# A change to a kernel

A Trainium2 kernel in raw Bass. Each change is traced through the code before it is run; then its result is given, and at the end why.

## The kernel

This version passes the check below. Parts that the changes do not touch are left out, as marked.

~~~python
from contextlib import ExitStack
import concourse.bass as bass
import numpy as np
from concourse import mybir
F32 = mybir.dt.float32
BF16 = mybir.dt.bfloat16
U8 = mybir.dt.uint8
I32 = mybir.dt.int32
U32 = mybir.dt.uint32
ALU = mybir.AluOpType
ACT = mybir.ActivationFunctionType
AX_X = mybir.AxisListType.X
T, D, G, DC = 64, 128, 6272, 96
P = 128
NC = G // P
KA = DC + 2
H0, DH0 = 4, 32
H1, DH1 = 16, 8
TOPK = 32
NEG = -1e30
FREQ = T + 1
RA = RB = 8
# ... lines 23 to 27 left out
NQ = H1 // SQ
GROUPS = [list(range(g, min(g + 4, NC))) for g in range(0, NC, 4)]
RING = 4
SLICE = 7
NSL = NC // SLICE
BANK = 512
SB0 = [(s, min(BANK, G - s)) for s in range(0, G, BANK)]
TWO_PI = 6.2831850
# ... lines 36 to 41 stand in the diff
BLOB_S = {"a_re": (P, D), "a_im": (P, D), "c_re": (P, D), "c_im": (P, D), "log_dt": (P, D),
          "turn0": (P, 1), "mask_h1": (P, H1)}
BLOB_M = {"film_w": (D, 4 * D), "wvT0": (D, DC), "g_in": (T, D), "b_in": (T, D), "g_out": (T, D), "b_out": (T, D),
          "gate": (P, 1), "sel_t": (P, T), "dft_x": (T, 2 * FREQ),
          "idft": (FREQ, 3 * T), "g_ffn": (D, 1), "b_ffn": (D, 1), "w1": (D, 4 * D), "b1T": (P, 4),
          "w2": (P, 4 * D), "eye_tri": (T, 2 * T), "gw1": (D, 32), "gb1": (32, 1), "gw2": (32, 32), "gb2": (32, 1),
          "u_w": (D, 32), "v_w": (D, 32), "conv": (D, 3), "out_w": (32, D), "iota8": (T, 8)}
BLOB_L = {"rgT": (D, 8), "moe_b1T": (P, 36),
          "wq1": (D, D), "wkT1": (D, KA), "wv1": (KA, D), "bq1": (D, 1), "scale1": (P, 1), "wo1": (P, NQ * D),
          "mask_q": (P, SQ), "sel_r": (P, P), "wk1": (KA, D), "rep_q": (P, KS), "wqT2": (D, D), "wkT2": (D, D), "wvT2": (D, D), "woT2": (D, D),
          "causal": (T, T), "mask_p": (P, 2), "wr": (D, 8), "norm_wT": (D, 8)}
BLOBS = {"blob_a": BLOB_A, "blob_s": BLOB_S, "blob_m": BLOB_M, "blob_l": BLOB_L}
ROWS = {0: {"film_b": 4 * D, "film_1": 4 * D, "out_b": D}, 32: {"moe_b2": 9 * D},
        64: {"e_mask": KA, "b2": D, "d_skip": D, "rb": 8, "bo1": D}}
ROWS_WIDTH = max(sum(t.values()) for t in ROWS.values())
def width(table):
    return sum(c for _, c in table.values())
def offsets(table):
    at, out = 0, {}
    for name, (r, c) in table.items():
        out[name] = (r, at, c)
        at += c
    return out
# ... lines 65 to 77 stand in the diff
q1_ps q1_bd qq1_ps qq1_bf ctx_bf v1_ps v1_sb
max_ps max_used negm1 fix_ps qq_fixed s1_ps p_ready pv_done acc_used z_part zt_ps o_ready y1_ps
qk2_ps q2_sb k2_bd v2_ps v2_bd s2_ps d2_ready p2_ready pT_ps pT_sb o2_ps o2_ready y2_ps
r6_ready h6_sb rt6_ps l6_max l6_exp e6_up_ps e6_gelu e6_gu e6_y_ps out_ready
# ... lines 82 to 85 left out
def perceiver_kernel(nc, dram, out):
    with ExitStack() as ctx:
        def sb(name, shape, dt=F32):
            return ctx.enter_context(nc.sbuf_tensor(name, shape, dt))
        S = {n: ctx.enter_context(nc.semaphore(n)) for n in SEMAPHORES}
        stack_ld = [ctx.enter_context(nc.semaphore(f"stack_ld{i}")) for i in range(2)]
        ld_ctxT = [ctx.enter_context(nc.semaphore(f"ld_ctxT{i}")) for i in range(4)]
        blob = {n: sb(n, [P, width(t)]) for n, t in BLOBS.items()}
        W = {}
        for bn, table in BLOBS.items():
            for n, (r, at, c) in offsets(table).items():
                W[n] = blob[bn][0:r, at:at + c]
# ... lines 98 to 103 left out
        onec = sb("onec", [P, 4 * T])
        one_at = {n: onec[part:part + 1, :] for part, table in ROWS.items() for n in table}
        ctxT = sb("ctxT", [P, G])
        ctxn = sb("ctxn", [P, NC * DC])
        scores = sb("scores", [P, 2 * G])
        late = sb("late", [P, G])
# ... lines 110 to 116 stand in the diff
                 late[:, 0:G // 2].bitcast(BF16)]
        kstack = [t[0:KS, a:a + G // 2].bitcast(BF16) for t, a in ((ctxn, 0), (moe_w1, 0), (ctxT, 0), (ctxT, G // 2))]
        e_gu = scores[:, G:G + 8 * 4 * P]
        e_dn = scores[:, G + 8 * 4 * P:G + 8 * 4 * P + 8 * 2 * D]
        gmask = ctxn[DC:DC + 1, 0:G // 4].bitcast(U8)
        tmask = sb("tmask", [P, 1], U8)
        st = sb("st", [T, 6]); mv = sb("mv", [T, 2]); ve = sb("ve", [T, 1]); rstd = sb("rstd", [T, 1])
        mhalf = sb("mhalf", [P, 1])
        x0 = sb("x0", [T, D]); xin = sb("xin", [T, D]); x0T = sb("x0T", [P, T])
        qq0 = sb("qq0", [KA, H0 * T])
        top = sb("top", [P, 2, TOPK])
# ... lines 128 to 134 stand in the diff
        xt2 = sb("xt2", [T, D]); nt = sb("nt", [T, D])
        nt2 = sb("nt2", [T, D]); x1 = sb("x1", [T, D]); uT = sb("uT", [P, T + 2])
        cumT = sb("cumT", [P, T]); g1 = sb("g1", [32, T]); ub = sb("ub", [32, T]); us = sb("us", [32, T])
        ge2 = sb("ge2", [32, T]); ge3 = sb("ge3", [32, T]); ge4 = sb("ge4", [32, T]); gpre = sb("gpre", [32, T]); rpre = sb("rpre", [T, 8])
# ... lines 139 to 144 left out
        mx = sb("mx", [P, 8, len(SB0)]); nm = sb("nm", [P, 8, 2])
        x4 = sb("x4", [T, D]); n4T = sb("n4T", [P, 2, T])
        q2 = sb("q2", [P, T]); m2 = sb("m2", [T, H1]); s2 = sb("s2", [T, H1])
        i2 = sb("i2", [T, H1]); ooT = sb("ooT", [P, T])
# ... lines 149 to 152 left out
        def carve(region, parts, *shapes):
            at, tiles = 0, []
            for shape in shapes:
                n = int(np.prod(shape))
                t = region[0:parts, at:at + n]
                if len(shape) > 1:
                    names = "abc"[:len(shape)]
                    t = t.rearrange(f"p ({' '.join(names)}) -> p {' '.join(names)}",
                                    **{k: v for k, v in zip(names, shape)})
                tiles.append(t)
                at += n
            assert at <= region.shape[1], (at, region.shape)
# ... lines 165 to 172 stand in the diff
        pre0, hid0, pab = carve(mid, P, (4 * T,), (4 * T,), (4 * D,))
        pa = pab[0:FREQ, 0:2 * D].rearrange("p (c d) -> p c d", c=2)
        pb = pab[0:FREQ, 2 * D:4 * D].rearrange("p (c d) -> p c d", c=2)
        y1 = xm
        pre, = carve(mid, P, (2, BANK))
        hid, krest = carve(probs, P, (9 * 4 * T,), (2, BANK))
        qbd, om = carve(ctxn[:, G // 2:], P, (H1, T), (2, SQ * T))
        qq1b_all, qst_all = carve(moe_w1[:, G // 2:], P, (H1 * T // 2,), (H1 * T // 2,))
        qrest, = carve(mid, P, (H1 * T,))
        qq1b, qst = qq1b_all[0:KA, :].bitcast(BF16), qst_all[0:KS, :].bitcast(BF16)
        o1, z1, zi, o2 = carve(mid, P, (NQ, T), (NQ, T), (NQ, T), (NQ, T))
# ... lines 184 to 195 stand in the diff
        @block.sync
# ... lines 197 to 210 stand in the diff
            sp.wait_ge(S["mask_row"], 4)
# ... lines 212 to 218 stand in the diff
            sp.dma_start(moe_w2, dram["moe_w2"]).then_inc(S["ld_w2"], 16)
            for m in range(H1 // 2):
                j = m // 2
                if m == 0:
                    sp.wait_ge(S["moe_y_ps"], 9)
                    sp.wait_ge(S["k_low"], len(SB0))
                elif m == 2:
                    sp.wait_ge(S["v1_ps"], len(SB0))
                    sp.wait_ge(S["ctx_bf"], 4)
                elif m % 2 == 0:
                    sp.wait_ge(S["s1_ps"], len(GROUPS) * (j - 1))
                slot = kstack[m % 4]
                if m < 4:
                    sp.dma_start(slot[48:64, :], dram["fill"][0:16, :].bitcast(BF16)).then_inc(stack_ld[j % 2], 16)
                    sp.dma_start(slot[SHIFT_ROW:SHIFT_ROW + 1, :], dram["fill"][16:17, :].bitcast(BF16)).then_inc(stack_ld[j % 2], 16)
                for row, kp, _ in STACK:
                    sp.dma_start(slot[row:row + PAIR, :], kpart[kp][PAIR * m:PAIR * (m + 1), :]).then_inc(stack_ld[j % 2], 16)
            sp.wait_ge(stack_ld[0], stack_count(2))
            sp.wait_ge(stack_ld[1], stack_count(3))
            sp.dma_start(e_gu, dram["e_gu"]).then_inc(S["ld_gu"], 16)
            sp.dma_start(e_dn, dram["e_dn"]).then_inc(S["ld_down"], 16)
            sp.wait_ge(S["out_ready"], 1)
            sp.dma_start(out, acc[:, 3, :]).then_inc(S["out_stored"], 16)
            sp.wait_ge(S["out_stored"], 16)
        @block.gpsimd
        def _(pool):
            chain = [0]
            def link(ins):
                chain[0] += 1
                ins.then_inc(S["pool_chain"], 1)
                pool.wait_ge(S["pool_chain"], chain[0])
            def rsqrt(n):
                pool.wait_ge(S["var_ready"], n)
# ... lines 252 to 271 stand in the diff
            tt(sar[:, :], sdt[:, :], W["a_re"], ALU.mult).then_inc(S["s4_theta"], 1)
            link(tt(sth[:, :], sdt[:, :], W["a_im"], ALU.mult))
            link(nc.gpsimd.tensor_scalar(stt_[:, :], sth[:, :], 1.0 / (2.0 * np.pi), 0.0, ALU.mult, ALU.add))
            for l in range(8):
                nc.gpsimd.tensor_scalar(turns[:, l, :], stt_[:, :], float(RB * l), 0.25, ALU.mult, ALU.add)
# ... lines 277 to 282 stand in the diff
            pool.wait_ge(S["s4_z"], 1)
            link(tt(g4[:, 4, :], smore[:, 0, :], smore[:, 1, :], ALU.mult))
            link(tt(g4[:, 5, :], smore[:, 0, :], smore[:, 2, :], ALU.mult))
            link(nc.gpsimd.tensor_scalar(g4[:, 6, :], g4[:, 4, :], 1.0, -1.0, ALU.mult, ALU.add))
            link(tt(g4[:, 7, :], g4[:, 6, :], W["a_re"], ALU.mult))
            link(tt(g4[:, 8, :], g4[:, 5, :], W["a_im"], ALU.mult))
            link(tt(g4[:, 9, :], g4[:, 7, :], g4[:, 8, :], ALU.add))
            link(tt(g4[:, 7, :], g4[:, 5, :], W["a_re"], ALU.mult))
            link(tt(g4[:, 8, :], g4[:, 6, :], W["a_im"], ALU.mult))
            link(tt(g4[:, 10, :], g4[:, 7, :], g4[:, 8, :], ALU.subtract))
            pool.wait_ge(S["s4_gain"], 1)
            link(tt(g4[:, 9, :], g4[:, 9, :], g4[:, 3, :], ALU.mult))
            link(tt(g4[:, 10, :], g4[:, 10, :], g4[:, 3, :], ALU.mult))
            link(tt(g4[:, 11, :], W["c_re"], g4[:, 9, :], ALU.mult))
            link(tt(g4[:, 12, :], W["c_im"], g4[:, 10, :], ALU.mult))
            link(tt(g4[:, 13, :], g4[:, 11, :], g4[:, 12, :], ALU.subtract))
            link(tt(g4[:, 11, :], W["c_re"], g4[:, 10, :], ALU.mult))
            link(tt(g4[:, 12, :], W["c_im"], g4[:, 9, :], ALU.mult))
            link(tt(g4[:, 14, :], g4[:, 11, :], g4[:, 12, :], ALU.add))
            nc.gpsimd.tensor_scalar(g4[0:64, 0, :], g4[0:64, 13, :], 2.0, 0.0, ALU.mult, ALU.add)
            nc.gpsimd.tensor_scalar(g4[64:128, 0, :], g4[64:128, 14, :], -2.0, 0.0, ALU.mult, ALU.add)
            nc.gpsimd.tensor_scalar(g4[0:64, 1, :], g4[0:64, 14, :], -2.0, 0.0, ALU.mult, ALU.add)
            link(nc.gpsimd.tensor_scalar(g4[64:128, 1, :], g4[64:128, 13, :], -2.0, 0.0, ALU.mult, ALU.add))
            pool.wait_ge(S["s4_sin"], 1)
            pool.wait_ge(S["s4_mag"], 1)
            al = g4[:, 0:1, :].to_broadcast([P, 8, D])
            be = g4[:, 1:2, :].to_broadcast([P, 8, D])
# ... lines 310 to 312 left out
            tt(s4p[:, :, :].rearrange("p d l -> p l d"), kint[:, 16:24, :], mags[:, 0:8, :], ALU.mult).then_inc(S["s4_pq"], 1)
            tt(s4q[:, :, :].rearrange("p d l -> p l d"), turns[:, 16:24, :], mags[:, 8:16, :], ALU.mult).then_inc(S["s4_pq"], 1)
            pool.wait_ge(S["ld_m"], 16)
            for j in range(3):
                nc.gpsimd.tensor_scalar(diag[:, j, :], W["ident"], W["conv"][:, j:j + 1], 0.0, ALU.mult, ALU.add)\
                    .then_inc(S["diag_ready"], 1)
            pool.wait_ge(S["topk_final"], 1)
            pool.wait_ge(S["mask_row"], 4)
            for i in range(4):
                a, b = ctx_cuts[i], ctx_cuts[i + 1]
                pool.wait_ge(ld_ctxT[i], 16)
                nc.gpsimd.tensor_scalar(ctx_bf[:, a:b], ctxT[0:KA, a:b], 1.0, 0.0, ALU.mult, ALU.add).then_inc(S["ctx_bf"], 1)
            def key_low(n):
                s, w = SB0[n]
                pool.wait_ge(S["k_mid"], n + 1)
                tt(kpart[2][:, s:s + w], krest[:, n % 2, 0:w], kpart[1][:, s:s + w], ALU.subtract).then_inc(S["k_low"], 1)
            done = 0
            for norm, keys in K_LOW:
                for n in range(done, keys):
                    key_low(n)
                if norm:
                    rsqrt(norm)
                done = keys
            for n in range(7, 11):
                rsqrt(n)
        @block.scalar
        def _(act):
            chain = [0]
            def link(ins):
                chain[0] += 1
                ins.then_inc(S["act_chain"], 1)
                act.wait_ge(S["act_chain"], chain[0])
# ... lines 345 to 350 stand in the diff
                last = A_(mags[:, 8 + l, :], sar[:, :], ACT.Exp, scale=float(l))
            link(A_(smore[:, 0, :], sar[:, :], ACT.Exp))
            last.then_inc(S["s4_mag"], 1)
            def evac_scores(n):
# ... lines 355 to 366 stand in the diff
                A_(ztop[:, k, :], top[:, k, :], ACT.Exp, bias=negm0[:, k:k + 1], accum_out=z0[:, k:k + 1])\
# ... lines 368 to 378 stand in the diff
                    if s >= 2:
                        act.wait_ge(S["slice_used"], s - 1)
                    slot = (s % 2) * 2 + k
# ... lines 382 to 391 stand in the diff
                s, w = SB0[n]
                act.wait_ge(S["k_ps"], n + 1)
                A_(kpart[0][:, s:s + w], A[:, n % 4, 0:w], ACT.Copy).then_inc(S["k_hi"], 1)
            def key_mid(n):
                s, w = SB0[n]
                act.wait_ge(S["k_rest"], n + 1)
                A_(kpart[1][:, s:s + w], krest[:, n % 2, 0:w], ACT.Copy).then_inc(S["k_mid"], 1)
# ... lines 399 to 406 left out
            A_(hid0[:, :], pre0[:, :], ACT.Gelu).then_inc(S["gelu0_ready"], 1)
# ... lines 408 to 410 left out
            A_(ge2[:, :], gpre[:, :], ACT.Exp, scale=-1.0).then_inc(S["g2_exp"], 1)
            keys_at("gla")
            act.wait_ge(S["route_pre"], 1)
            A_(rex[:, :], rpre[:, :], ACT.Exp, scale=-1.0).then_inc(S["route_exp"], 1)
            keys_at("moe")
            key_mid(len(SB0) - 1)
            for p in range(5):
                act.wait_ge(S["moe_pre"], p + 1)
                w = BANK if p < 4 else 256
                A_(hid[:, p * BANK:p * BANK + w], pre[:, p % 2, 0:w], ACT.Gelu).then_inc(S["moe_gelu"], 1)
            for b in range(V_GAP):
                act.wait_ge(S["v1_ps"], b + 1)
                A_(v1[:, 4 * b * D:(4 * b + 4) * D], B[b % 2][:, :], ACT.Copy).then_inc(S["v1_sb"], 1)
            act.wait_ge(S["qst_ps"], 1)
            A_(qst[:, :], A[0:KS, 2:4, :].rearrange("p a b -> p (a b)"), ACT.Copy).then_inc(S["qst_hi"], 1)
            act.wait_ge(S["qst_rest"], 1)
            A_(qst[64:KS, :], qrest[64:KS, :], ACT.Copy).then_inc(S["qst_mid"], 1)
            for b in range(V_GAP, 13):
                act.wait_ge(S["v1_ps"], b + 1)
                n = min(4, NC - 4 * b)
                A_(v1[:, 4 * b * D:(4 * b + n) * D], B[b % 2][:, 0:n * D], ACT.Copy).then_inc(S["v1_sb"], 1)
# ... lines 432 to 443 left out
            A_(p2[:, :, :], d2[:, :, :], ACT.Exp).then_inc(S["p2_ready"], 1)
            act.wait_ge(S["l6_max"], 1)
            A_(ex6[:, :], B[3][0:T, 0:8], ACT.Exp, bias=nm6[:, :], accum_out=z6[:, :]).then_inc(S["l6_exp"], 1)
            for p in range(4):
                act.wait_ge(S["e6_up_ps"], p + 1)
                src = A[:, p, :].rearrange("p (e u f t) -> p e u f t", e=2, u=2, f=2)[:, :, 0, :, :]
                A_(gl6[:, 2 * p:2 * p + 2, :, :], src, ACT.Gelu).then_inc(S["e6_gelu"], 1)
        @block.vector
        def _(dve):
# ... lines 453 to 455 left out
            def link(ins):
                chain[0] += 1
                ins.then_inc(S["vec_chain"], 1)
                dve.wait_ge(S["vec_chain"], chain[0])
            def layernorm(dst, src, signal=None, meanwhile=None):
                link(V.bn_stats(st[:, :], src))
                link(V.bn_aggr(mv[:, :], st[:, :]))
                V.tensor_scalar_add(ve[:, :], mv[:, 1:2], EPS_LN).then_inc(S["var_ready"], 1)
# ... lines 464 to 466 left out
                dve.wait_ge(S["rstd_ready"], norm[0])
# ... lines 468 to 481 left out
            V.tensor_tensor(q0bd[:, :].rearrange("p (h t) -> p h t", h=H0),
                            B[0][:, T:2 * T].unsqueeze(1).to_broadcast([P, H0, T]),
                            W["mask_h0"].unsqueeze(2).to_broadcast([P, H0, T]), ALU.mult).then_inc(S["q0_bd"], 1)
            dve.wait_ge(S["qq0_ps"], 1)
            V.tensor_copy(qq0[:, :], B[1][0:KA, 0:H0 * T]).then_inc(S["qq0_sb"], 1)
            layernorm(xin[:, :], x0[:, :])
            def chunk_max(n):
                k, (s, w) = n // len(SB0), SB0[n % len(SB0)]
                dve.wait_ge(S["scores_evac"], n + 1)
                for i in range(w // P):
                    c = s // P + i
                    last = V.max(cand[:, k, 8 * c:8 * c + 8], scores[:, k * G + c * P:k * G + (c + 1) * P])
                last.then_inc(S["scores_max"], 1)
            def top32(k):
                dve.wait_ge(S["scores_max"], len(SB0) * (k + 1))
                for r in range(TOPK // 8):
                    src = cand if r == 0 else cwork
                    link(V.max(top[:, k, 8 * r:8 * r + 8], src[:, k, :]))
                    if r < TOPK // 8 - 1:
                        link(V.match_replace(cwork[:, k, :], top[:, k, 8 * r:8 * r + 8], src[:, k, :], -3e38))
                tau = top[:, k, TOPK - 1:TOPK]
                V.tensor_scalar(negm0[:, k:k + 1], top[:, k, 0:1], -1.0, None, ALU.mult).then_inc(S["cand_ready"], 1)
                link(V.tensor_scalar(ge[:, :], cand[:, k, :], tau, None, ALU.is_ge))
                link(V.tensor_reduce(cnt[:, 2 * k:2 * k + 1], ge[:, :], AX_X, ALU.add))
                link(V.tensor_reduce(cnt[:, 2 * k + 1:2 * k + 2],
                                     ge[:, :].rearrange("p (c e) -> p c e", e=8)[:, :, 7], AX_X, ALU.add))
# ... lines 508 to 514 stand in the diff
                    link(V.tensor_scalar(g4[:, 14, :], stt_[:, :], 1.0, 0.25, ALU.mult, ALU.add))
                    link(V.tensor_scalar(g4[:, 13, :], g4[:, 14, :], ROUND, ROUND, ALU.add, ALU.subtract))
                    link(V.tensor_scalar(g4[:, 12, :], stt_[:, :], ROUND, ROUND, ALU.add, ALU.subtract))
                    link(V.tensor_tensor(smore[:, 3, :], g4[:, 14, :], g4[:, 13, :], ALU.subtract))
                    V.tensor_tensor(smore[:, 4, :], stt_[:, :], g4[:, 12, :], ALU.subtract).then_inc(S["s4_cs"], 1)
                    dve.wait_ge(S["s4_inv"], 1)
                    V.reciprocal(g4[:, 3, :], g4[:, 2, :]).then_inc(S["s4_gain"], 1)
            top32(0)
# ... lines 523 to 538 stand in the diff
            need_exact = dve.value_load(flag[0:1, 0:1], min_val=0, max_val=1)
            with dve.If(need_exact > 0):
                step = [0]
                def slow(ins):
# ... lines 543 to 548 stand in the diff
                        src = tile if r == 0 else late[:, :]
                        slow(V.max(top[:, k, 8 * r:8 * r + 8], src))
                        slow(V.match_replace(late[:, :], top[:, k, 8 * r:8 * r + 8], src, -3e38))
                    slow(V.tensor_scalar(late[:, :], late[:, :], -2e38, -1e36, ALU.is_gt, ALU.mult))
                    slow(V.tensor_tensor(tile, tile, late[:, :], ALU.add))
            V.tensor_scalar(negm0[:, :], top[:, :, 0], -1.0, None, ALU.mult).then_inc(S["topk_final"], 1)
            dve.wait_ge(S["topk_final"], 1)
            V.tensor_scalar(rz0[:, :], top[:, :, 0], -1.0, None, ALU.mult).then_inc(S["negm0"], 2)
            dve.wait_ge(S["ld_tmask"], 16)
# ... lines 558 to 574 stand in the diff
                    dve.wait_ge(S["ld_rows"], 16 * len(ROWS))
                    V.scalar_tensor_tensor(W["film_1"], W["film_b"], W["gate"][0:1, :], W["film_1"],
                                           ALU.mult, ALU.add).then_inc(S["film_row"], 1)
                    link(V.tensor_tensor(xin[:, :], xin[:, :], W["g_in"], ALU.mult))
                    link(V.tensor_tensor(xin[:, :], xin[:, :], W["b_in"], ALU.add))
            def key_rest(place):
                for n in range(*K_AT[place]):
                    s, w = SB0[n]
                    dve.wait_ge(S["k_hi"], n + 1)
                    if n >= 2:
# ... lines 585 to 592 stand in the diff
            link(V.tensor_tensor(sh[:, :], x0[:, :], B[1][0:T, 3 * D:4 * D], ALU.add))
            key_rest("film")
            dve.wait_ge(S["xf_ps"], 1)
            xf = B[2][0:FREQ, 0:2 * D].rearrange("p (c d) -> p c d", c=2)
            dve.wait_ge(S["kf_sb"], 1)
            V.tensor_tensor(pa[:, :, :], xf, kf[:, 0:1, :].to_broadcast([FREQ, 2, D]), ALU.mult)
            V.tensor_tensor(pb[:, :, :], xf, kf[:, 1:2, :].to_broadcast([FREQ, 2, D]), ALU.mult).then_inc(S["prod_ready"], 1)
            key_rest("xf")
            dve.wait_ge(S["y_ps"], 1)
# ... lines 602 to 608 left out
            dve.wait_ge(S["up0_ps"], 1)
            V.tensor_tensor(pre0[:, :].rearrange("p (c t) -> p c t", c=4), B[3][:, 0:4 * T].rearrange("p (c t) -> p c t", c=4),
                            W["b1T"].unsqueeze(2).to_broadcast([P, 4, T]), ALU.add).then_inc(S["pre0_ready"], 1)
# ... lines 612 to 688 left out
            V.tensor_tensor(qbd[:, :, :], q1[:, :].unsqueeze(1).to_broadcast([P, H1, T]),
                            W["mask_h1"].unsqueeze(2).to_broadcast([P, H1, T]), ALU.mult).then_inc(S["q1_bd"], 1)
            dve.wait_ge(S["qq1_ps"], 2)
            V.tensor_copy(qq1b[:, :], A[0:KA, 0:2, :].rearrange("p a b -> p (a b)")).then_inc(S["qq1_bf"], 1)
# ... lines 693 to 700 left out
            def shift_quad(j):
                dve.wait_ge(S["max_used"], 2 * len(SB0) * (j + 1))
# ... lines 703 to 716 left out
            for j in range(NQ):
# ... lines 718 to 721 left out
                dve.wait_ge(S["pv_done"], len(GROUPS) * (j + 1))
                for i in range(2):
                    V.tensor_tensor(om[:, i, :].rearrange("p (h t) -> p h t", h=SQ),
                                    B[i][:, 0:SQ * T].rearrange("p (h t) -> p h t", h=SQ),
                                    W["mask_q"].unsqueeze(2).to_broadcast([P, SQ, T]), ALU.mult).then_inc(S["acc_used"], 1)
# ... lines 727 to 741 left out
            V.tensor_tensor(kbd[:, :, :], B[3][:, T:2 * T].unsqueeze(1).to_broadcast([P, H1, T]),
                            W["mask_h1"].unsqueeze(2).to_broadcast([P, H1, T]), ALU.mult).then_inc(S["k2_bd"], 1)
            dve.wait_ge(S["v2_ps"], 1)
            V.tensor_tensor(vbd[:, :, :, :], B[0][:, 0:D].rearrange("p (q h c) -> p q h c", h=2, c=8),
                            W["mask_p"].unsqueeze(1).unsqueeze(3).to_broadcast([P, 8, 2, 8]), ALU.mult).then_inc(S["v2_bd"], 1)
# ... lines 747 to 755 left out
            V.tensor_copy(pT[:, :, :], A[:, 2, :].rearrange("p (q t) -> p q t", q=8)).then_inc(S["pT_sb"], 1)
            dve.wait_ge(S["o2_ps"], 1)
            V.tensor_tensor(oo[:, :].rearrange("p (h c) -> p h c", c=8), B[1][0:T, 0:D].rearrange("p (h c) -> p h c", c=8),
                            i2[:, :].unsqueeze(2).to_broadcast([T, H1, 8]), ALU.mult).then_inc(S["o2_ready"], 1)
# ... lines 760 to 767 left out
            V.scalar_tensor_tensor(ve[:, :], msq[:, 0:1], EPS_RMS, mv[:, 1:2], ALU.add, ALU.add).then_inc(S["var_ready"], 1)
            V.tensor_scalar_add(nt[:, :], u6[:, :], 0.0).then_inc(S["norm_ready"], 1)
            norm[0] += 1
            dve.wait_ge(S["rstd_ready"], norm[0])
# ... lines 772 to 776 left out
            V.tensor_tensor(h6e[:, :, :], h6T[:, :].unsqueeze(1).to_broadcast([P, 8, T]),
                            W["norm_wT"].unsqueeze(2).to_broadcast([P, 8, T]), ALU.mult).then_inc(S["h6_sb"], 1)
# ... lines 779 to 809 left out
        def _(pe):
            mm = nc.tensor.matmul
            idT = W["ident"][0:T, 0:T]
            def one(out_, lhsT, rhs, start=True, stop=True):
                return mm(out_, lhsT, rhs, start=start, stop=stop)
# ... lines 815 to 821 left out
            one(B[1][0:KA, 0:H0 * T], W["wkT0"], q0bd[:, :], stop=False)
            one(B[1][0:KA, 0:H0 * T], W["e_mask"], one_at["e_mask"], start=False).then_inc(S["qq0_ps"], 1)
            pe.wait_ge(S["qq0_sb"], 1)
            for n in range(2 * len(SB0)):
# ... lines 826 to 832 stand in the diff
                one(A[:, n % 4, 0:w], qq0[:, k * P:(k + 1) * P], ctxT[0:KA, s:s + w]).then_inc(S["scores_ps"], 1)
# ... lines 834 to 890 stand in the diff
                    if n >= 4:
                        pe.wait_ge(S["k_rest"], n - 3)
                    one(A[:, n % 4, 0:w], W["wk1"], ctxT[0:KA, s:s + w]).then_inc(S["k_ps"], 1)
            pe.wait_ge(S["kf_sb"], 1)
            pe.wait_ge(S["film_row"], 1)
            pe.wait_ge(S["flag_ps"], 1)
            pe.wait_ge(S["topk_final"], 1)
            one(B[1][0:T, :], one_at["film_b"][:, 0:T], W["film_1"], stop=False)
            pe.wait_ge(S["cT_sb"], 1)
            pe.wait_ge(S["wcf_sb"], 1)
            one(B[1][0:T, :], cT[:, :], wcf[:, :], start=False).then_inc(S["film_ps"], 1)
            pe.wait_ge(S["ld_l"], 16)
            project_keys("film")
            pe.wait_ge(S["xm_ready"], 1)
            for c in range(2):
                last = one(B[2][0:FREQ, c * D:(c + 1) * D], W["dft_x"][:, c * FREQ:(c + 1) * FREQ], xm2[:, :])
            last.then_inc(S["xf_ps"], 1)
            project_keys("xf")
            pe.wait_ge(S["prod_ready"], 1)
# ... lines 910 to 913 left out
            one(yo, W["idft"][:, 2 * T:], pa[:, 1, :], start=False).then_inc(S["y_ps"], 1)
# ... lines 915 to 920 left out
            last.then_inc(S["up0_ps"], 1)
# ... lines 922 to 951 left out
            one(B[3][0:T, 0:8], one_at["rb"][:, 0:T], W["rb"], start=False).then_inc(S["route_ps"], 1)
# ... lines 953 to 969 left out
            pe.wait_ge(S["k_rest"], len(SB0))
# ... lines 971 to 993 left out
            for i in range(2):
                one(A[0:KA, i, :], W["wkT1"], qbd[:, 8 * i:8 * i + 8, :].rearrange("p h t -> p (h t)")).then_inc(S["qq1_ps"], 1)
# ... lines 996 to 1132 left out
    for row, _, _ in STACK:
# ... lines 1134 to 1141 left out
def lay_out(i):
# ... lines 1143 to 1147 left out
    x0, a0, m0, x1, a1, m1 = ({k[len(s):]: v for k, v in i.items() if k.startswith(s)} for s in
# ... lines 1149 to 1173 left out
    w["scale1"] = over(x1["scale"], P).reshape(P, 1)
    w["wo1"] = np.concatenate([np.tile(x1["Wo"][32 * j:32 * j + 32], (4, 1)) for j in range(NQ)], 1)
# ... lines 1176 to 1178 left out
    w["wr"], w["norm_wT"] = m1["Wr"], m1["norm_w"].T
    out = {}
    for bn, table in BLOBS.items():
        a = np.zeros((P, width(table)), np.float32)
# ... lines 1183 to 1185 left out
    out["rows"] = np.zeros((3, ROWS_WIDTH), np.float32)
    for part, table in ROWS.items():
        at = 0
        for n, k in table.items():
            out["rows"][part // 32, at:at + k] = w[n]
            at += k
# ... lines 1192 to 1198 stand in the diff
    out["moe_w1"] = np.concatenate([m0["w1"].transpose(1, 0, 2).reshape(D, -1), m0["sw1"]], 1)
    out["moe_w2"] = np.concatenate([m0["w2"].reshape(32, P, D), m0["sw2"].reshape(4, P, D)], 0).transpose(1, 0, 2).reshape(P, -1)
    out["e_gu"] = np.concatenate([m1["Wg"], m1["Wu"]], 2).transpose(1, 0, 2).reshape(D, -1)
    out["e_dn"] = m1["Wd"].reshape(16, P, D).transpose(1, 0, 2).reshape(P, -1)
    return {k: np.ascontiguousarray(a) for k, a in out.items()}
def kernel(**inputs):
# ... lines 1205 to 1208 left out
    dram = {n: nc.dram_tensor(f"in_{n}", a.shape, mybir.dt.from_np(a.dtype), kind="ExternalInput").ap()
            for n, a in arrays.items()}
    out = nc.dram_tensor("out", (T, D), F32, kind="ExternalOutput").ap()
    perceiver_kernel(nc, dram, out)
    r = _run(nc, [{f"in_{n}": a for n, a in arrays.items()}], core_ids=[0])
    return r.results[0]["out"].reshape(1, T, D)
~~~

## The check

Each version is built for the chip and then run in the instruction-level simulator with its race detector on. The run must end, and the outputs must be finite and agree with the reference within bounds. A version can fail by a data race, a semaphore race, a deadlock, NaN or inf, wrong values, a read of memory that it has not written, or a refusal by the build. The simulator fills memory that was never written with NaN and refuses most reads of bytes that still belong to an earlier tile.

## Change 1, to the kernel above

~~~diff
--- before.py
+++ after.py
@@ -36,6 +36,8 @@
 ROUND = 1.5 * 2.0 ** 23
 K_AT = {"film": (0, 1), "xf": (1, 2), "y": (2, 4), "up": (4, 5), "mlp": (5, 8), "gla": (8, 10), "moe": (10, 13)}
 K_LOW = [(3, 2), (4, 4), (5, 4), (6, 9), (None, 13)]
+KF_AT = 4
+SIN_AT, TURNS_AT = 13, 7
 V_GAP = 5
 EPS_LN, EPS_RMS = 1e-5, 1e-6
 BLOB_A = {"x": (T, D), "ident": (P, P), "wq0": (D, D), "wkT0": (D, KA), "mask_h0": (P, H0)}
@@ -65,13 +67,13 @@
 SEMAPHORES = """
 tokT_ps tokT_sb norm_ready k_ps k_hi k_rest k_mid k_low qst_ps qst_hi qst_rest qst_mid qst_sb
 ld_a ld_s ld_m ld_l ld_rows ld_gmask ld_tmask ld_ctx ld_dft ld_w1 ld_w2 ld_gu ld_down out_stored
-var_ready rstd_ready ctx_aug mask_row
+var_ready rstd_ready mask_row
 q0_ps q0_bd qq0_ps qq0_sb
 scores_ps scores_evac scores_max cand_ready negm0 z0_ready sel0_ready
 rep_ready flag_ps topk_final e_ready w_ready slice_used attnT_ps attnT_sb
 dt_ready s4_theta s4_turns s4_sin s4_mag s4_pq m1_ps m1_sb kf_ps kf_sb
 s4_z s4_cs s4_inv s4_gain
-wcf_ps wcf_sb film_row cT_ps cT_sb film_ps xm_ready xf_ps prod_ready y_ps up0_ps
+wcf_ps wcf_sb film_row c2T_ps c2T_sb c2_ps c2_sb cT_ps cT_sb film_ps xm_ready xf_ps prod_ready y_ps up0_ps
 pre0_ready gelu0_ready mlp0_ps
 ut_ps ut_sb g1_ps g1_sb g2_ps g2_pre g2_exp glob_ready diag_ready blk1_ps
 route_ps route_pre route_exp moe_up_ps moe_pre moe_gelu moe_y_ps moe_acc
@@ -110,7 +112,6 @@
         probs = sb("probs", [P, RING * 1024])
         moe_w1 = sb("moe_w1", [P, 9 * 4 * D])
         moe_w2 = ctxn[:, 0:9 * 4 * D]
-        attnT = late[:, 0:NC * T]
         ctx_bf = late[0:KA, NC * T:NC * T + G // 2].bitcast(BF16)
         v1 = scores[:, 0:NC * D]
         kpart = [scores[:, G:G + G // 2].bitcast(BF16), scores[:, G + G // 2:2 * G].bitcast(BF16),
@@ -128,7 +129,8 @@
         cnt = sb("cnt", [P, 4]); bad = sb("bad", [P, 2]); flag = sb("flag", [1, 2], I32)
         flagf = sb("flagf", [1, 4])
         negm0 = sb("negm0", [P, 2]); ztop = sb("ztop", [P, 2, TOPK]); z0 = sb("z0", [P, 2]); rz0 = sb("rz0", [P, 2])
-        tmf = sb("tmf", [P, 1]); seln = sb("seln", [P, 2, T])
+        tmf = sb("tmf", [P, 1]); seln = sb("seln", [P, T]); rho = sb("rho", [P, 1])
+        c2T = sb("c2T", [DC, P]); c2 = sb("c2", [P, DC])
         cT = sb("cT", [DC, T]); wcf = probs[0:DC, RING * 1024 - 4 * D:RING * 1024];
         xm = sb("xm", [T, D]); xm2 = sb("xm2", [T, D]); kf = sb("kf", [FREQ, 2, D])
         sh = sb("sh", [T, D]); xt = sb("xt", [T, D]); hn = sb("hn", [T, D]); hT = sb("hT", [P, T])
@@ -165,8 +167,9 @@
             return tiles
         mid = sb("mid", [P, 2 * 2 * NC * 8])
         cand, cwork = carve(mid, P, (2, NC * 8), (2, NC * 8))
-        m1, dft_k = carve(late, P, (8, D), (RB * 2 * FREQ,))
-        s4p, s4q, g4, ge = carve(moe_w1, P, (D, RA), (D, RB), (16, D), (NC * 8,))
+        s4p, s4q, g4, _, ge = carve(moe_w1, P, (D, RA), (D, RB), (16, D), (16,), (NC * 8,))
+        m1, dft_k = carve(moe_w1[:, D * (RA + RB):], P, (8, D), (RB * 2 * FREQ,))
+        attnT, = carve(mid, P, (3, BANK))
         turns, kint = carve(late, P, (24, D), (24, D))
         mags, smore = carve(probs, P, (16, D), (5, D))
         sdt, sar, sth, stt_, q0bd = carve(scores[:, 2 * G - 6 * D:2 * G], P, (D,), (D,), (D,), (D,), (H0 * T,))
@@ -184,12 +187,13 @@
         kbd, d2_all, p2_all, pT = carve(probs, P, (H1, T), (H1, T), (H1, T), (8, T))
         d2, p2 = d2_all[0:T], p2_all[0:T]
         vbd, = carve(mid[:, 4 * NQ * T:], P, (8, 2, 8))
-        h6e, gl6, gu6 = carve(attnT, P, (8, T), (8, 2, T), (8, 2, T))
+        h6e, gl6, gu6 = carve(late, P, (8, T), (8, 2, T), (8, 2, T))
         u1 = v = n3 = n4 = hn
         h6, oo = nt2, nt2
         A = ctx.enter_context(nc.psum_tensor("A", [P, 4, BANK], F32))
         B = [ctx.enter_context(nc.psum_tensor(f"B{i}", [P, BANK], F32)) for i in range(4)]
         block = ctx.enter_context(nc.Block())
+        attn_bank = [B[2], B[3], A[:, 0, :], A[:, 1, :]]
         def chunk_cols(t, c):
             return t[:, c * P:(c + 1) * P]
         ctx_cuts = [0, 3 * BANK, 6 * BANK, 9 * BANK, G]
@@ -197,14 +201,13 @@
         def _(sp):
             sp.dma_start(blob["blob_a"][:, :], dram["blob_a"]).then_inc(S["ld_a"], 16)
             sp.dma_start(gmask, dram["gmask"]).then_inc(S["ld_gmask"], 16)
+            sp.dma_start(blob["blob_s"][:, :], dram["blob_s"]).then_inc(S["ld_s"], 16)
             for part, table in ROWS.items():
                 n = sum(table.values())
                 sp.dma_start(rows[part:part + 1, 0:n], dram["rows"][part // 32:part // 32 + 1, 0:n]).then_inc(S["ld_rows"], 16)
             for i in range(4):
                 a, b = ctx_cuts[i], ctx_cuts[i + 1]
-                sp.dma_start(ctxT[0:DC, a:b], dram["ctxT"][:, a:b]).then_inc(ld_ctxT[i], 16)
-                if i == 0:
-                    sp.dma_start(blob["blob_s"][:, :], dram["blob_s"]).then_inc(S["ld_s"], 16)
+                sp.dma_start(ctxT[0:KA, a:b], dram["ctxT"][:, a:b]).then_inc(ld_ctxT[i], 16)
             sp.dma_start(tmask[:, :], dram["tmask"]).then_inc(S["ld_tmask"], 16)
             sp.dma_start(blob["blob_m"][:, :], dram["blob_m"]).then_inc(S["ld_m"], 16)
             sp.dma_start(blob["blob_l"][:, :], dram["blob_l"]).then_inc(S["ld_l"], 16)
@@ -212,7 +215,7 @@
             sp.dma_start(ctxn[:, :], dram["ctxn"]).then_inc(S["ld_ctx"], 16)
             sp.wait_ge(S["s4_pq"], 2)
             sp.dma_start(dft_k, dram["dft_k"]).then_inc(S["ld_dft"], 16)
-            sp.wait_ge(S["m1_ps"], 1)
+            sp.wait_ge(S["kf_ps"], 1)
             sp.wait_ge(S["rep_ready"], 1)
             sp.dma_start(moe_w1[:, :], dram["moe_w1"]).then_inc(S["ld_w1"], 16)
             sp.wait_ge(S["cT_ps"], 1)
@@ -252,20 +255,7 @@
                 nc.gpsimd.tensor_tensor(rstd[:, :], ve[:, :], mhalf[0:T, :], ALU.pow).then_inc(S["rstd_ready"], 1)
                 pool.wait_ge(S["rstd_ready"], n)
             link(nc.gpsimd.memset(mhalf[:, :], -0.5))
-            for i in range(4):
-                a, b = ctx_cuts[i], ctx_cuts[i + 1]
-                nc.gpsimd.memset(ctxT[DC:KA, a:b], 1.0).then_inc(S["ctx_aug"], 1)
-            pool.wait_ge(S["ctx_aug"], 4)
             rsqrt(1)
-            pool.wait_ge(S["ld_gmask"], 16)
-            for i in range(4):
-                a, b = ctx_cuts[i], ctx_cuts[i + 1]
-                pool.wait_ge(S["ctx_aug"], i + 1)
-                nc.gpsimd.tensor_scalar(ctxT[DC:DC + 1, a:b], gmask[:, a:b], -1.0, -NEG, ALU.add, ALU.mult)\
-                    .then_inc(S["mask_row"], 1)
-                pool.wait_ge(S["mask_row"], i + 1)
-                if i == 0:
-                    rsqrt(2)
             tt = nc.gpsimd.tensor_tensor
             pool.wait_ge(S["dt_ready"], 1)
             pool.wait_ge(S["ld_s"], 16)
@@ -277,6 +267,7 @@
                 nc.gpsimd.tensor_scalar(turns[:, 8 + l, :], stt_[:, :], float(RB * l), 0.0, ALU.mult, ALU.add)
                 last = nc.gpsimd.tensor_scalar(turns[:, 16 + l, :], stt_[:, :], float(l), W["turn0"], ALU.mult, ALU.add)
             last.then_inc(S["s4_turns"], 1)
+            rsqrt(2)
             link(tt(g4[:, 0, :], W["a_re"], W["a_re"], ALU.mult))
             link(tt(g4[:, 1, :], W["a_im"], W["a_im"], ALU.mult))
             tt(g4[:, 2, :], g4[:, 0, :], g4[:, 1, :], ALU.add).then_inc(S["s4_inv"], 1)
@@ -345,6 +336,11 @@
             A_ = nc.scalar.activation
             act.wait_ge(S["ld_s"], 16)
             A_(sdt[:, :], W["log_dt"], ACT.Exp).then_inc(S["dt_ready"], 1)
+            act.wait_ge(S["ld_gmask"], 16)
+            for i in range(4):
+                a, b = ctx_cuts[i], ctx_cuts[i + 1]
+                act.wait_ge(ld_ctxT[i], 16)
+                A_(ctxT[DC:DC + 1, a:b], gmask[:, a:b], ACT.Copy, scale=-NEG, bias=NEG).then_inc(S["mask_row"], 1)
             act.wait_ge(S["s4_theta"], 1)
             for l in range(8):
                 A_(mags[:, l, :], sar[:, :], ACT.Exp, scale=float(RB * l))
@@ -355,12 +351,12 @@
                 k, (s, w) = n // len(SB0), SB0[n % len(SB0)]
                 act.wait_ge(S["scores_ps"], n + 1)
                 A_(scores[:, k * G + s:k * G + s + w], A[:, n % 4, 0:w], ACT.Copy).then_inc(S["scores_evac"], 1)
-            for n in range(4):
+            for n in range(SIN_AT):
                 evac_scores(n)
             act.wait_ge(S["s4_cs"], 1)
             A_(turns[:, :, :], kint[:, :, :], ACT.Sin, scale=TWO_PI).then_inc(S["s4_sin"], 1)
             A_(smore[:, 1:3, :], smore[:, 3:5, :], ACT.Sin, scale=TWO_PI).then_inc(S["s4_z"], 1)
-            for n in range(4, 2 * len(SB0)):
+            for n in range(SIN_AT, 2 * len(SB0)):
                 evac_scores(n)
             for k in range(2):
                 act.wait_ge(S["negm0"], k + 1)
@@ -368,11 +364,10 @@
                     .then_inc(S["z0_ready"], 1)
             act.wait_ge(S["s4_pq"], 2)
             act.wait_ge(S["topk_final"], 1)
-            banks = [list(range(b, min(b + 8, NC))) for b in range(0, NC, 8)]
             def evac_attn(b):
                 act.wait_ge(S["attnT_ps"], b + 1)
-                a, n = banks[b][0], len(banks[b])
-                A_(attnT[:, a * T:(a + n) * T], B[2 + b % 2][:, 0:n * T], ACT.Copy).then_inc(S["attnT_sb"], 1)
+                n = len(GROUPS[b]) * P
+                A_(attnT[:, b % 3, 0:n], attn_bank[b % 4][:, 0:n], ACT.Copy).then_inc(S["attnT_sb"], 1)
             done = 0
             for s in range(NSL):
                 for k in range(2):
@@ -382,10 +377,10 @@
                     A_(probs[:, slot * 896:(slot + 1) * 896],
                        scores[:, k * G + s * 896:k * G + (s + 1) * 896], ACT.Exp, bias=negm0[:, k:k + 1])\
                         .then_inc(S["e_ready"], 1)
-                while s >= 1 and done < len(banks) and banks[done][-1] < SLICE * (s - 1):
+                while s >= 1 and GROUPS[done][-1] < SLICE * (s - 1):
                     evac_attn(done)
                     done += 1
-            while done < len(banks):
+            while done < len(GROUPS):
                 evac_attn(done)
                 done += 1
             def key_hi(n):
@@ -508,7 +503,7 @@
                 link(V.tensor_tensor(bad[:, k:k + 1], cnt[:, 2 * k:2 * k + 1], cnt[:, 2 * k + 1:2 * k + 2], ALU.add))
             for n in range(len(SB0)):
                 chunk_max(n)
-                if n == 1:
+                if n == TURNS_AT - 1:
                     dve.wait_ge(S["s4_turns"], 1)
                     link(V.tensor_scalar(kint, turns, ROUND, ROUND, ALU.add, ALU.subtract))
                     link(V.tensor_tensor(kint, turns, kint, ALU.subtract))
@@ -523,16 +518,8 @@
             for n in range(len(SB0), 2 * len(SB0)):
                 chunk_max(n)
             top32(1)
-            dve.wait_ge(S["m1_ps"], 1)
-            for q in range(2):
-                V.tensor_tensor(m1[:, 4 * q:4 * q + 4, :].rearrange("p g (d b) -> p (g d) b", b=RB),
-                                A[:, q, :].rearrange("p (g d b) -> p (g d) b", g=4, b=RB),
-                                W["mask_h1"].unsqueeze(1).unsqueeze(3).to_broadcast([P, 4, H1, RB])
-                                .rearrange("p g d b -> p g d b"), ALU.mult).then_inc(S["m1_sb"], 1)
             dve.wait_ge(S["scores_evac"], 2 * len(SB0))
             V.tensor_scalar_add(rz0[:, :], bad[:, :], 0.0).then_inc(S["rep_ready"], 1)
-            dve.wait_ge(S["kf_ps"], 1)
-            V.tensor_copy(kf[:, :, :], A[0:FREQ, 3, 0:2 * D].rearrange("p (c d) -> p c d", c=2)).then_inc(S["kf_sb"], 1)
             dve.wait_ge(S["flag_ps"], 1)
             link(V.tensor_reduce(flagf[:, 0:1], B[1][0:1, 0:2], AX_X, ALU.add))
             link(V.tensor_scalar(flag[:, 0:1], flagf[:, 0:1], float(2 * P * TOPK), None, ALU.is_gt))
@@ -543,6 +530,7 @@
                     step[0] += 1
                     ins.then_inc(S["vec_slow"], 1)
                     dve.wait_ge(S["vec_slow"], step[0])
+                dve.wait_ge(S["s4_pq"], 2)
                 for k in range(2):
                     tile = scores[:, k * G:(k + 1) * G]
                     for r in range(TOPK // 8):
@@ -558,17 +546,29 @@
             link(V.tensor_copy(tmf[:, :], tmask[:, :]))
             dve.wait_ge(S["z0_ready"], 2)
             link(V.reciprocal(rz0[:, :], z0[:, :]))
+            link(V.tensor_tensor(rho[:, :], z0[:, 1:2], rz0[:, 0:1], ALU.mult))
             link(V.tensor_scalar(rz0[:, :], rz0[:, :], tmf[:, :], 1.0 / H0, ALU.mult, ALU.mult))
             dve.wait_ge(S["ld_m"], 16)
-            for k in range(2):
-                V.tensor_scalar(seln[:, k, :], W["sel_t"], rz0[:, k:k + 1], None, ALU.mult).then_inc(S["sel0_ready"], 1)
+            V.tensor_scalar(seln[:, :], W["sel_t"], rz0[:, 1:2], None, ALU.mult).then_inc(S["sel0_ready"], 1)
             for s in range(NSL):
+                e = [probs[:, ((s % 2) * 2 + k) * 896:((s % 2) * 2 + k + 1) * 896] for k in range(2)]
                 for k in range(2):
                     dve.wait_ge(S["e_ready"], 2 * s + k + 1)
-                    slot = (s % 2) * 2 + k
-                    e = probs[:, slot * 896:(slot + 1) * 896]
-                    V.scalar_tensor_tensor(e, scores[:, k * G + s * 896:k * G + (s + 1) * 896],
-                                           top[:, k, TOPK - 1:TOPK], e, ALU.is_ge, ALU.mult).then_inc(S["w_ready"], 1)
+                    last = V.scalar_tensor_tensor(e[k], scores[:, k * G + s * 896:k * G + (s + 1) * 896],
+                                                  top[:, k, TOPK - 1:TOPK], e[k], ALU.is_ge, ALU.mult)
+                link(last)
+                V.scalar_tensor_tensor(e[0], e[0], rho[:, :], e[1], ALU.mult, ALU.add).then_inc(S["w_ready"], 1)
+                if s == 0:
+                    dve.wait_ge(S["m1_ps"], 1)
+                    for q in range(2):
+                        V.tensor_tensor(m1[:, 4 * q:4 * q + 4, :].rearrange("p g (d b) -> p (g d) b", b=RB),
+                                        A[:, q, :].rearrange("p (g d b) -> p (g d) b", g=4, b=RB),
+                                        W["mask_h1"].unsqueeze(1).unsqueeze(3).to_broadcast([P, 4, H1, RB])
+                                        .rearrange("p g d b -> p g d b"), ALU.mult).then_inc(S["m1_sb"], 1)
+                if s == KF_AT:
+                    dve.wait_ge(S["kf_ps"], 1)
+                    V.tensor_copy(kf[:, :, :], A[0:FREQ, 3, 0:2 * D].rearrange("p (c d) -> p c d", c=2))\
+                        .then_inc(S["kf_sb"], 1)
                 if s == 2:
                     dve.wait_ge(S["wcf_ps"], 1)
                     V.tensor_scalar(wcf[:, :], A[0:DC, 2, :], W["gate"][0:DC, :], None, ALU.mult).then_inc(S["wcf_sb"], 1)
@@ -585,8 +585,12 @@
                         dve.wait_ge(S["k_low"], n - 1)
                     V.tensor_tensor(krest[:, n % 2, 0:w], A[:, n % 4, 0:w], kpart[0][:, s:s + w], ALU.subtract)\
                         .then_inc(S["k_rest"], 1)
+            dve.wait_ge(S["c2T_ps"], 1)
+            V.tensor_copy(c2T[:, :], B[0][0:DC, 0:P]).then_inc(S["c2T_sb"], 1)
+            dve.wait_ge(S["c2_ps"], 1)
+            V.tensor_copy(c2[:, :], B[1][:, 0:DC]).then_inc(S["c2_sb"], 1)
             dve.wait_ge(S["cT_ps"], 1)
-            V.tensor_copy(cT[:, :], B[0][0:DC, 0:T]).then_inc(S["cT_sb"], 1)
+            V.tensor_copy(cT[:, :], B[0][0:DC, P:P + T]).then_inc(S["cT_sb"], 1)
             dve.wait_ge(S["film_ps"], 1)
             link(V.tensor_tensor(xm[:, :], xin[:, :], B[1][0:T, 0:D], ALU.mult))
             V.tensor_tensor(xm2[:, :], xm[:, :], B[1][0:T, D:2 * D], ALU.add).then_inc(S["xm_ready"], 1)
@@ -826,7 +830,6 @@
                 k, (s, w) = n // len(SB0), SB0[n % len(SB0)]
                 if k == 0 and s in ctx_cuts:
                     pe.wait_ge(ld_ctxT[ctx_cuts.index(s)], 16)
-                    pe.wait_ge(S["ctx_aug"], ctx_cuts.index(s) + 1)
                     pe.wait_ge(S["mask_row"], ctx_cuts.index(s) + 1)
                 if n >= 4:
                     pe.wait_ge(S["scores_evac"], n - 3)
@@ -834,57 +837,63 @@
             pe.wait_ge(S["ld_m"], 16)
             pe.wait_ge(S["scores_evac"], 2 * len(SB0))
             one(A[0:DC, 2, :], W["wvT0"], W["film_w"]).then_inc(S["wcf_ps"], 1)
+            pe.wait_ge(S["rep_ready"], 1)
+            one(B[1][0:1, 0:2], onec[:, 0:1], bad[:, :]).then_inc(S["flag_ps"], 1)
             pe.wait_ge(S["s4_pq"], 2)
             for g in range(8):
                 last = one(A[:, g // 4, (g % 4) * P:(g % 4 + 1) * P],
                            s4p[:, 16 * g:16 * g + 16, :].rearrange("p d l -> p (d l)"),
                            s4q[:, 16 * g:16 * g + 16, :].rearrange("p d l -> p (d l)"))
             last.then_inc(S["m1_ps"], 1)
-            pe.wait_ge(S["ld_dft"], 16)
-            pe.wait_ge(S["m1_sb"], 2)
-            for ri_ in range(2):
-                o = A[0:FREQ, 3, ri_ * D:(ri_ + 1) * D]
-                for bb in range(RB):
-                    last = one(o, dft_k[:, (bb * 2 + ri_) * FREQ:(bb * 2 + ri_ + 1) * FREQ],
-                               m1[:, :, :].rearrange("p g (d b) -> p b (g d)", b=RB)[:, bb, :],
-                               start=(bb == 0), stop=(bb == RB - 1 and ri_ == 1))
-                if ri_ == 0:
-                    last = one(o, one_at["d_skip"][:, 0:FREQ], W["d_skip"], start=False)
-            last.then_inc(S["kf_ps"], 1)
-            pe.wait_ge(S["rep_ready"], 1)
-            one(B[1][0:1, 0:2], onec[:, 0:1], bad[:, :]).then_inc(S["flag_ps"], 1)
-            pe.wait_ge(S["sel0_ready"], 2)
+            def spectrum():
+                pe.wait_ge(S["ld_dft"], 16)
+                pe.wait_ge(S["m1_sb"], 2)
+                for ri_ in range(2):
+                    o = A[0:FREQ, 3, ri_ * D:(ri_ + 1) * D]
+                    for bb in range(RB):
+                        last = one(o, dft_k[:, (bb * 2 + ri_) * FREQ:(bb * 2 + ri_ + 1) * FREQ],
+                                   m1[:, :, :].rearrange("p g (d b) -> p b (g d)", b=RB)[:, bb, :],
+                                   start=(bb == 0), stop=(bb == RB - 1 and ri_ == 1))
+                    if ri_ == 0:
+                        last = one(o, one_at["d_skip"][:, 0:FREQ], W["d_skip"], start=False)
+                last.then_inc(S["kf_ps"], 1)
             pe.wait_ge(S["ld_ctx"], 16)
-            banks = [list(range(b, min(b + 8, NC))) for b in range(0, NC, 8)]
             def values(b):
                 pe.wait_ge(S["attnT_sb"], b + 1)
-                for c in banks[b]:
-                    last = one(B[0][0:DC, 0:T], ctxn[:, c * DC:(c + 1) * DC], attnT[:, c * T:(c + 1) * T],
+                for i, c in enumerate(GROUPS[b]):
+                    last = one(B[0][0:DC, 0:P], ctxn[:, c * DC:(c + 1) * DC], attnT[:, b % 3, i * P:(i + 1) * P],
                                start=(c == 0), stop=(c == NC - 1))
-                if b == len(banks) - 1:
-                    last.then_inc(S["cT_ps"], 1)
-            for c in range(NC):
-                s, i = divmod(c, SLICE)
-                if i == 0:
-                    pe.wait_ge(S["w_ready"], 2 * s + 2)
-                b = c // 8
-                if c % 8 == 0 and b >= 2:
-                    pe.wait_ge(S["attnT_sb"], b - 1)
-                for k in range(2):
-                    slot = (s % 2) * 2 + k
-                    last = one(B[2 + b % 2][:, (c % 8) * T:(c % 8 + 1) * T],
-                               probs[:, slot * 896 + i * P:slot * 896 + (i + 1) * P], seln[:, k, :],
-                               start=(k == 0), stop=(k == 1))
-                if c in (banks[b][-1],) and i == SLICE - 1:
-                    last.then_inc(S["attnT_ps"], 1)
-                    pe.nop().then_inc(S["slice_used"], 1)
-                elif c == banks[b][-1]:
-                    last.then_inc(S["attnT_ps"], 1)
-                elif i == SLICE - 1:
-                    last.then_inc(S["slice_used"], 1)
-                if c == banks[b][-1] and b >= 1:
-                    values(b - 1)
-            values(len(banks) - 1)
+                if b == len(GROUPS) - 1:
+                    last.then_inc(S["c2T_ps"], 1)
+            for b, cs in enumerate(GROUPS):
+                if b == 2:
+                    pe.wait_ge(S["m1_sb"], 2)
+                if b >= 4:
+                    pe.wait_ge(S["attnT_sb"], b - 3)
+                for i, c in enumerate(cs):
+                    s = c // SLICE
+                    if c % SLICE == 0:
+                        pe.wait_ge(S["w_ready"], s + 1)
+                    last = nc.tensor.transpose(attn_bank[b % 4][:, i * P:(i + 1) * P],
+                                               probs[:, (s % 2) * 2 * 896 + (c % SLICE) * P:(s % 2) * 2 * 896 + (c % SLICE + 1) * P],
+                                               W["ident"])
+                    if c == cs[-1]:
+                        last.then_inc(S["attnT_ps"], 1)
+                    if c % SLICE == SLICE - 1:
+                        (pe.nop() if c == cs[-1] else last).then_inc(S["slice_used"], 1)
+                if b >= 2:
+                    values(b - 2)
+                if b == 3:
+                    spectrum()
+            values(len(GROUPS) - 2)
+            values(len(GROUPS) - 1)
+            pe.wait_ge(S["flag_ps"], 1)
+            pe.wait_ge(S["topk_final"], 1)
+            pe.wait_ge(S["c2T_sb"], 1)
+            nc.tensor.transpose(B[1][:, 0:DC], c2T[:, :], W["ident"][0:DC, 0:DC]).then_inc(S["c2_ps"], 1)
+            pe.wait_ge(S["c2_sb"], 1)
+            pe.wait_ge(S["sel0_ready"], 1)
+            one(B[0][0:DC, P:P + T], c2[:, :], seln[:, :]).then_inc(S["cT_ps"], 1)
             def project_keys(place):
                 for n in range(*K_AT[place]):
                     s, w = SB0[n]
@@ -1192,7 +1201,7 @@
     out["dft_k"] = w["dft_k"]
     out["fill"] = np.concatenate([np.zeros((16, G // 2), np.uint32), np.full((1, G // 2), 0x3F803F80, np.uint32)], 0).view(np.float32)
     c = i["ctx_768"][0]
-    out["ctxT"] = c.T
+    out["ctxT"] = np.concatenate([c.T, np.zeros((1, G), np.float32), np.ones((1, G), np.float32)], 0)
     out["ctxn"] = c.reshape(NC, P, DC).transpose(1, 0, 2).reshape(P, -1)
     out["gmask"] = i["mask_BxS2_bf1"].view(np.uint8).reshape(1, G)
     out["tmask"] = dup(i["mask_BxS_bf1"].view(np.uint8).reshape(T, 1))
~~~

### Trace

1. Hunks, in diff order.
 - Constants KF_AT=4, SIN_AT=13, TURNS_AT=7. Semaphore `ctx_aug` goes; `c2T_ps/sb` and `c2_ps/sb` come.
 - `attnT` moves from `late` to `mid` as (3,512). `seln` becomes [P,T]; `rho`, `c2T`, `c2` are new.
 - `m1` and `dft_k` move from `late` to `moe_w1[:, 2048:]`, and `ge` gets a 16-column pad. `h6e..` carve `late`. `attn_bank` = B2, B3, A0, A1.
 - Sync: `blob_s` earlier, `ctxT` loads 98 rows, the `moe_w1` load waits `kf_ps`.
 - Pool: memsets and mask rows go, `rsqrt(2)` moves after turns. ACT: mask rows, 13 evacuations before Sin, attention evacuation by group of four.
 - DVE: turns work at n=6, m1 masking at s=0, kf copy at s=4, heads merged by `rho`, slow-path wait, c2T/c2 copies.
 - PE: transposes, `spectrum()`, c2 chain. Host: `ctxT` gains a zero and a one row.

2. Mask rows. Does row 96 exist before its first read? DMA writes rows 0..97, then ACT waits `ld_ctxT[i]` and writes row 96 as gmask*1e30-1e30: 0 for mask 1, -1e30 for mask 0. The Trainium skill states the affine is one fused multiply-add, so the 1 case cancels exactly. Row 97 is ones from the host. PE waits both the load and `mask_row`. `gmask` lives in `ctxn`, whose DMA waits `mask_row` 4. Closed.

3. Pool order. `rsqrt(2)` now follows `s4_turns`. After `rsqrt(1)`, and apart from Pool's own `link` waits, turns need `dt_ready` and `ld_s` only among printed waits. DVE blocks in its second `layernorm` until then, with no turns work pending on DVE. `s4_inv` comes after; DVE waits it at n=6, later than that layernorm. No cycle.

4. Sin placement. DVE at n=6 needs `scores_evac` 7; ACT gives 13 before waiting `s4_cs`. The scratch `stt_` sits in the last 768 columns of `scores`, first overwritten by evacuation n=23. ACT reaches that after `s4_cs`, which follows DVE's reads and `s4_turns`. Closed.

5. `moe_w1` layout in columns: s4p 0..1024, s4q ..2048, g4 ..4096, pad ..4112, ge 4112..4504 (limit 4608). m1 is 2048..3072 and dft_k 3072..4112. Does dft_k touch ge? It ends exactly at 4112. The dft DMA waits `s4_pq` 2, after the printed g4 use; DVE's g4 work feeds `s4_cs` and `s4_gain`, which precede it. m1 is written after `m1_ps`, itself after `s4_pq`. The whole-buffer load waits `kf_ps` (s4p, s4q, m1, dft_k all read) and `rep_ready` (ge done). Closed.

6. `late`. `topk_final` formerly implied `m1_ps`; now it does not. The slow path gained `dve.wait_ge(S["s4_pq"], 2)`. Pool's ctx_bf (3136..6272) overlaps kint[16:24] (5120..6144), read by Pool's own earlier `tt` for s4p. Both are Pool instructions, with each core keeping to its own partitions and taking instructions in order, so the read precedes the write. ACT waits `s4_pq` 2 before overwriting `mags` in `probs`. Closed.

7. attnT in `mid`: 1536 of 1568 columns. `cand/cwork` there are finished before `topk_final`, which ACT waits. Slot reuse: evacuation b writes slot b%3 after `attnT_ps` b+1. PE issues values(b-3) after group b-1 and before group b, and matmuls complete in program order per the Trainium skill. So the old slot is free.

8. PSUM banks. A0/A1 hold m1 products; group 2 waits `m1_sb` 2. Group b reuses its bank after `attnT_sb` b-3, the evacuation of b-4. A2 (wcf) and A3 (kf) are outside the set. B0 gathers c2T in columns 0..127. cT goes to 128..191 only after `c2T_sb`. B1 receives c2 after `topk_final`, when the flag reads are over; film writes B1 after `cT_sb`, which DVE gives after the c2 copy. `project_keys("film")` follows `kf_sb` and `wcf_sb`.

9. Deadlock by hand. ACT s=2 needs slice_used 1 (c=6, group 1): free. It then evacuates group 0. s=3 needs c=13, group 3; before it values(0) wants attnT_sb 1: present. ACT then evacuates groups 1 and 2. s=4 needs c=20, group 5; before it values(1) wants 2, values(2) wants 3: present. `spectrum()` wants `m1_sb` from DVE s=0 and `ld_dft`. ACT evacuates 3, 4. s=5 needs c=27, group 6; values(3) wants 4: present. Then 5, 6. s=6 needs c=34, group 8; values(5) wants 6: present. Last: group 12 wants attnT_sb 9 and ACT drains the rest. DVE at s=4 waits `kf_ps`, due after group 3, whose c=14,15 need w_ready 3 only. No cycle.

10. Merge. `link(last)` waits the second masking, and in the FIFO the first is older. Result e0*z1/z0+e1, later scaled by tmf/(4*z1): e0/z0+e1/z1, as before. z is at least 1, since the top entry contributes exp(0). Then `w_ready` is one per slice, PE waits s+1. Shapes: ctxn chunk [128,96] with attnT [128,128] gives [96,128]; transposed to [128,96]; with seln [128,64] gives [96,64]. Matches cT. All fp32 transposes; PSUM to SBUF by DVE or ACT.

11. `slice_used` by `pe.nop()`. It is used where c ends both a group and a slice: c=27 and c=48. Before the change, banks ended at 7, 15, 23, 31, 39, 47, 48, so the nop fell only on 48, which no ACT wait needs. Now c=27 carries slice_used 4, and ACT at s=5 waits exactly that before rewriting slot 2 (columns 1792..2687), read by c=21..27. Does another wait cover c=21..27? At that time ACT has consumed attnT_ps 5 only, groups 0..4. So this ordering hangs on the nop. The Trainium skill says a sequencer nop's increment may fire while earlier matmuls are in flight, so on silicon this is a possible race. The nop follows the transposes in the PE stream; whether the checker separates its increment from their completion is not shown by printed lines. ACT still has a semaphore hop and access latency before its first write.

12. Weighing. Data values, layouts and waits close. The one exposed access is ACT's s=5 exp into the slot read by transposes 21..27, closed only if the nop's increment is taken in PE order. Forecast: a pass is more likely, with a data race at that slot as the chief alternative.

Verdict before the run: it passes the check (chance of passing: 66 in 100).

### Result

The version failed with a data race.

~~~text
RaceCondition: Single-core race (core 0)
WRITE(late) without proper synchronization with prior op READ(late) which is Pool instruction #63, but this WRITE is only synchronized with Pool instructions through #62.
Prior Instruction I-238 :  PL TensorTensor wait:S[pool_chain]>=26 out=[dt.float32@moe_w1_set:[[4608, 128], [1, 8], [8, 128]]] in=[dt.float32@late_set+5120:[[6272, 128], [1, 1024]], dt.float32@probs_set:[[4096, 128], [1, 1024]]] op=AluOpType.mult  update:S[s4_pq]++1
Current Instruction I-251 :  PL TensorScalarPtr wait:S[ld_ctxT2]>=16 out=[dt.bfloat16@late_set+9344:[[12544, 98], [1, 1536]]] in=[dt.float32@ctxT_set+3072:[[6272, 98], [1, 1536]], 1, 0] op0=AluOpType.mult reverse0=False op1=AluOpType.add reverse1=False apply_transpose=False is_tensor_scalar_addr=False is_scalar_tensor_tensor=False is_tensor_tensor_scan=False negate_second_output=False  update:S[ctx_bf]++1
~~~

## Trying a fix

The message says Pool #63, the `tt` for `s4p`, reads `late` from 5120 (3072 + 16*128, `kint[:, 16:24]`), and the i=2 `ctx_bf` write, columns 4672..5440, is ordered only through #62. Formerly `topk_final` came after DVE's `m1_ps` wait, hence after `s4_pq` 2. The change moved that wait into slice 0, leaving Pool queue order, which is not completion. A repair needs Pool itself to wait `s4_pq` 2 before the loop; this also covers `kpart[2]` over `turns[:, 16:24]`. DVE's slow-path wait is conditional, and delaying `topk_final` would undo the move. The same slip stands at `pe.nop()`: c=27 signals `slice_used` without awaiting its transposes. Waiting `attnT_ps` there supplies completion.

~~~diff
--- before.py
+++ after.py
@@ -309,4 +309,5 @@
                     .then_inc(S["diag_ready"], 1)
             pool.wait_ge(S["topk_final"], 1)
+            pool.wait_ge(S["s4_pq"], 2)
             pool.wait_ge(S["mask_row"], 4)
             for i in range(4):
@@ -881,4 +882,6 @@
                         last.then_inc(S["attnT_ps"], 1)
                     if c % SLICE == SLICE - 1:
+                        if c == cs[-1]:
+                            pe.wait_ge(S["attnT_ps"], b + 1)
                         (pe.nop() if c == cs[-1] else last).then_inc(S["slice_used"], 1)
                 if b >= 2:
~~~

Both `s4_pq` increments come from earlier Pool instructions, so the new wait orders #63 and its successor before every later Pool write to `late` and cannot deadlock. The PE wait counts b+1 increments already issued, at c=27 and c=48, so it cannot deadlock either. No space or increment count changes. The remaining risk is a second fault hidden behind the first, in a left-out line or in the new transpose chain; a pass is still the likelier outcome. Chance of passing: 80 in 100.

The patched version passed the check.

The run confirms that the Pool wait removes the reported race; the patched version was not run on a chip. The Pool wait gives the checker the completion order that it asked for. Pool itself need not wait on `s4_pq`, as the try says: a wait by Pool on a signal that another engine gives after its own `s4_pq` 2 wait would carry the same order, as `topk_final` did before the change. No run tested the `pe.nop()` hunk alone, so it is not proven. With that hunk PE stands until group 6's and group 12's transposes complete before the next `values` call. At c=48 that order is unneeded, since ACT waits `slice_used` only to 5.

## Why change 1 failed

The rule that decides the case comes from the message: the checker wants a semaphore path or an explicit drain before a Pool write even when the earlier read of the same bytes is Pool's own.

Before the change three DVE waits ahead of `topk_final` carried that path: `m1_ps`, `kf_ps` and `flag_ps`. PE gave `flag_ps` after its own `pe.wait_ge(S["s4_pq"], 2)`; the change moves the flag matmul ahead of it. The `kf_ps` wait moved with `m1_ps`.

A chip would not be harmed by this pair. Both operands in `late` start at partition 0, so one core owns the same partitions in both instructions. The Trainium skill (GPSIMD engine) says a core starts the next instruction after its share of the current one. The checker is stricter here.

The trace in hindsight. Step 6 went wrong. It found the exact pair, then closed it with "Both are Pool instructions, with each core keeping to its own partitions and taking instructions in order, so the read precedes the write." That argument fits the chip. It was assumed, without checking, that the checker grants it.

The step had already noted that `topk_final` no longer implies `m1_ps`. In the printed code Pool had no wait on `s4_pq` after its two increments, while most of Pool's other dependent work goes through `link`.

Step 12 then said "Data values, layouts and waits close" and named only the `slice_used` increment on `pe.nop()`. That second fault, which step 11 found, is real by the Trainium skill (PSUM): a nop's increment is no completion signal. No run shows it, and the patched version puts a wait on `attnT_ps` before the nop.

Step 8 gave a false reason for a safe access. It said that film writes B1 after `cT_sb`, but the first film matmul, `one(B[1][0:T, :], one_at["film_b"][:, 0:T], W["film_1"], stop=False)`, stands before `pe.wait_ge(S["cT_sb"], 1)`. The copy of c2 out of B1 is protected by the earlier `pe.wait_ge(S["c2_sb"], 1)`.

To carry over. When a change moves a cross-engine wait past a signal, list every pair that signal used to order, same-engine Pool pairs in a reused buffer included, and ask for a semaphore path, or for a same-engine pair an explicit drain, on the unconditional branch. Judge the checker and the chip separately.
